# A change to a kernel

A Trainium2 kernel in Tile. Each change is traced through the code before it is run; then its result is given, and at the end why.

## The inputs

From the reference program:

~~~python
kernel_name = 'mk_adaln_ffn_d1_seqx_r4_c95fc1'
~~~

The reference program's inputs, by name, type and shape:

~~~text
x: float32 [32, 64, 1024]
itok_B_8_3872: int32 [32]
L0_cond_log_dt: float32 [64]
L0_cond_C: float32 [64, 64, 2]
L0_cond_log_A_real: float32 [64, 64]
L0_cond_A_imag: float32 [64, 64]
L0_cond_D: float32 [64]
L0_ffn_gate_qweight: int32 [128, 2752]
L0_ffn_gate_scales: float16 [8, 2752]
L0_ffn_gate_zeros: int32 [8, 344]
L0_ffn_up_qweight: int32 [128, 2752]
L0_ffn_up_scales: float16 [8, 2752]
L0_ffn_up_zeros: int32 [8, 344]
L0_ffn_down_qweight: int32 [344, 1024]
L0_ffn_down_scales: float16 [22, 1024]
L0_ffn_down_zeros: int32 [22, 128]
~~~

## The kernel

This version passes the check below. Parts that the changes do not touch are left out, as marked.

~~~python
from contextlib import ExitStack, nullcontext
import numpy as np
import concourse.bass as bass
import concourse.tile as tile
from concourse import mybir
from concourse._compat import with_exitstack
F32 = mybir.dt.float32
F16 = mybir.dt.float16
F8 = mybir.dt.float8e4
I32 = mybir.dt.int32
I8 = mybir.dt.int8
U8 = mybir.dt.uint8
AF = mybir.ActivationFunctionType
ALU = mybir.AluOpType
SIZE = {F32: 4, I32: 4, F16: 2}
PSUM = bass.MemoryType.PSUM
DRAM = bass.MemoryType.DRAM
B, H, L, N = 32, 64, 1024, 64
INTER = 2752
GH, GI = 8, 22
NT = 43
GU_CHUNKS = [(0, 512), (512, 512), (1024, 512), (1536, 512), (2048, 512), (2560, 192)]
KSCALE = 64.0
# ... lines 24 to 32 stand in the diff
LN2_LO = -2.12194440e-4
TWO_PI = 6.283185307179586
EXPM1 = (0.00139338, 0.00836325, 0.04166646, 0.16666577, 0.5, 1.0)
def split_bits(v, *bits):
    parts = []
    for b in bits:
        e = np.floor(np.log2(abs(v)))
        q = 2.0 ** (e - b + 1)
        p = np.floor(v / q) * q
        parts.append(float(p))
        v -= p
    return parts + [float(np.float32(v))]
C1, C2, C3 = split_bits(TWO_PI, 8, 8)
NCONST = 108
def shape_constants():
    c = np.zeros((128, NCONST), np.float32)
    c[:, 0:32] = np.arange(32)
    c[:, 32:64] = 32 * np.arange(32)
    c[:64, 64], c[64:, 64] = 0.0, -0.25
    c[:64, 65], c[64:, 65] = -0.25, 0.0
    c[:64, 66], c[64:, 66] = 2.0, -2.0
    c[:, 76] = 1.0
    c[:, 68:76] = np.arange(128)[:, None] + 128 * np.arange(8)[None, :]
    return c
def head_coefficients(nc, side, co, temp, prm, sgn, h0, nh):
    t = lambda n=1: temp([128, n, nh], F32) if n > 1 else temp([128, nh], F32)
    ts, tt, stt = nc.vector.tensor_scalar, nc.vector.tensor_tensor, nc.vector.scalar_tensor_tensor
    gt, gs = side.tensor_tensor, side.tensor_scalar
    hs = slice(h0, h0 + nh)
    wide = lambda a: a.unsqueeze(1).to_broadcast([128, 2, nh])
    def expm1_parts(x):
        n = x.shape[1] if len(x.shape) == 3 else 1
        k, r, q, p2 = t(n), t(n), t(n), t(n)
        ts(k, x, LOG2E, MAGIC, ALU.mult, ALU.add)
        ts(k, k, -MAGIC, None, ALU.add)
        stt(r, k, -LN2_HI, x, ALU.mult, ALU.add)
        stt(r, k, -LN2_LO, r, ALU.mult, ALU.add)
        ts(p2.bitcast(I32), k, 127.0, 8388608.0, ALU.add, ALU.mult)
        ts(q, r, EXPM1[0], None, ALU.mult)
        for c in EXPM1[1:]:
            stt(q, q, c, r, ALU.add, ALU.mult)
        return q, p2
    ex = t(2)
    ts(ex, prm[:, 0:2, hs], -87.0, 88.0, ALU.max, ALU.min)
    q, p2 = expm1_parts(ex)
    stt(ex, q, 1.0, p2, ALU.add, ALU.mult)
    ea, dt = ex[:, 0], ex[:, 1]
    aim, c2 = prm[:, 2, hs], prm[:, 3:5, hs]
    na, wh, wl = (co[k][:, hs] for k in ("na", "wh", "wl"))
    w, m = t(), t()
    stt(na, ea, -1.0, dt, ALU.mult, ALU.mult)
    tt(w, aim, dt, ALU.mult)
    yield
    ts(wh, w, 1.0 / TWO_PI, MAGIC / 8192.0, ALU.mult, ALU.add)
    ts(wh, wh, -MAGIC / 8192.0, None, ALU.add)
    stt(wl, wh, -C1, w, ALU.mult, ALU.add)
    stt(wl, wh, -C2, wl, ALU.mult, ALU.add)
    stt(wl, wh, -C3, wl, ALU.mult, ALU.add)
    ts(m, wh, MAGIC, -MAGIC, ALU.add, ALU.add)
    tt(wh, wh, m, ALU.subtract)
    ts(wl, wl, 1.0 / TWO_PI, None, ALU.mult)
    fr, sn, sh = t(), t(), t()
    tt(fr, wh, wl, ALU.add)
    ts(fr, fr, 0.5, -0.5, ALU.min, ALU.max)
    a2, m2, d, p, q2, wri, sd, wa, wb = t(), t(), t(), t(2), t(2), t(2), t(2), t(2), t(2)
    gt(a2, ea, ea, ALU.mult)
    gt(m2, aim, aim, ALU.mult)
    gt(d, a2, m2, ALU.add)
    gt(p, c2, wide(ea), ALU.mult)
    gt(q2, c2, wide(aim), ALU.mult)
    gt(wri[:, 0], q2[:, 1], p[:, 0], ALU.subtract)
    gt(wri[:, 1], q2[:, 0], p[:, 1], ALU.add)
    yield
    nc.scalar.activation(sh, fr, AF.Sin, scale=3.1415925)
    nc.scalar.activation(sn, fr, AF.Sin, scale=6.283185)
    nc.vector.reciprocal(d, d)
    gs(sd[:, 0], d, sgn, None, ALU.mult)
# ... lines 110 to 114 left out
    ts(x2, na, -87.0, None, ALU.max)
    q, p2 = expm1_parts(x2)
    em, e = t(), t()
    tt(em, q, p2, ALU.mult)
    stt(e, q, 1.0, p2, ALU.add, ALU.mult)
    stt(em, p2, -1.0, em, ALU.add, ALU.add)
    cm, n0, n1 = t(), t(), t()
    stt(cm, sh, -2.0, sh, ALU.mult, ALU.mult)
    stt(n0, cm, 1.0, em, ALU.add, ALU.mult)
    tt(n1, e, sn, ALU.mult)
    tt(n0, n0, cm, ALU.add)
    ab = co["ab"][:, :, hs]
    tt(wa, wa, wide(n0), ALU.mult)
    tt(wb, wb, wide(n1), ALU.mult)
    tt(ab[:, 0], wa[:, 0], wb[:, 0], ALU.add)
    tt(ab[:, 1], wa[:, 1], wb[:, 1], ALU.subtract)
    yield
def decay_tables(nc, pool, co, cst, h0):
    xd = pool.tile([128, 8, 64], F32, name=f"xd{h0 // 8}", bufs=1, tag=f"xd{h0 // 8 % 4}")
    for h in range(8):
        nc.scalar.activation(xd[:, h, :], cst[:, 0:64], AF.Exp, scale=co["na"][:, h0 + h:h0 + h + 1])
    return xd
def decay_tables_wide(nc, pool, co, cst, h0, nh):
    xd = pool.tile([128, nh, 64], F32, name=f"xw{nh}")
    for h in range(0, nh, 8):
        nc.gpsimd.tensor_tensor(
            xd[:, h:h + 8], co["na"][:, h0 + h:h0 + h + 8].unsqueeze(2).to_broadcast([128, 8, 64]),
            cst[:, 0:64].unsqueeze(1).to_broadcast([128, 8, 64]), ALU.mult)
    yield
    nc.scalar.activation(xd, xd, AF.Exp)
    yield [xd[:, h:h + 8] for h in range(0, nh, 8)]
def phase_tables(nc, side, pool, co, cst, h0, nh):
    ts, tt, stt = nc.vector.tensor_scalar, nc.vector.tensor_tensor, nc.vector.scalar_tensor_tensor
    hs = slice(h0, h0 + nh)
    idx = cst[:, 0:64].unsqueeze(1).to_broadcast([128, nh, 64])
    per = lambda a, n: a[:, hs].unsqueeze(2).to_broadcast([128, nh, n])
    t = lambda name, n: pool.tile([128, nh, n], F32, name=name)
    off1, off2 = cst[:, 64:65], cst[:, 65:66]
    ph, pl = t("ph", 64), t("pl", 64)
    tt(ph, per(co["wh"], 64), idx, ALU.mult)
    side.tensor_tensor(pl, per(co["wl"], 64), idx, ALU.mult)
    r1, r2 = t("r1", 64), t("r2", 32)
    ts(r1, ph, off1, MAGIC, ALU.add, ALU.add)
    ts(r2, ph[:, :, 32:], off2, MAGIC, ALU.add, ALU.add)
    stt(r1, r1, MAGIC, ph, ALU.subtract, ALU.subtract)
    stt(r2, r2, MAGIC, ph[:, :, 32:], ALU.subtract, ALU.subtract)
    stt(r1, r1, off1, pl, ALU.subtract, ALU.subtract)
    stt(r2, r2, off2, pl[:, :, 32:], ALU.subtract, ALU.subtract)
    for r in (r1, r2):
        nc.scalar.activation(r, r, AF.Sin, scale=3.1415925)
    for r in (r1, r2):
        sq_op = nc.scalar.activation(r, r, AF.Square, scale=1.4142135623730951)
    return r1, r2, sq_op
def kernel_factors(nc, pool, co, xd, s1, s2, h0, nh):
    tt, stt = nc.vector.tensor_tensor, nc.vector.scalar_tensor_tensor
    per = lambda a: a[:, h0:h0 + nh].unsqueeze(2).to_broadcast([128, nh, 32])
    t = lambda name: pool.tile([128, 8, 32], F32, name=name, bufs=2)[:, :nh, :]
    e1, e2 = t("e1t"), t("e2t")
    stt(e2, s1[:, :, :32], 1.0, xd[:, :, :32], ALU.subtract, ALU.mult)
    stt(e1, s1[:, :, 32:], 1.0, per(co["ab"][:, 0]), ALU.subtract, ALU.mult)
    stt(s2, s2, 1.0, per(co["ab"][:, 1]), ALU.subtract, ALU.mult)
    tt(e1, e1, s2, ALU.add)
    last = tt(e1, e1, xd[:, :, 32:], ALU.mult)
    return e1, e2, last
class ScratchPool:
    def __init__(self, take):
        self.take = take
    def tile(self, shape, dtype, name):
        return self.take(shape, dtype, name)
class Core:
    def __init__(self, ctx, tc, io):
        self.tc, self.nc, self.io = tc, tc.nc, io
        pool = lambda name, **k: ctx.enter_context(tc.tile_pool(name=name, **k))
        self.keep = pool("keep", bufs=1)
        self.cv = pool("cv", bufs=2)
        self.fw = pool("fw", bufs=2)
# ... lines 191 to 211 stand in the diff
    def dve(self, ns):
        self.lag = max(-LAG_LIMIT, min(LAG_LIMIT, self.lag + ns))
# ... lines 214 to 220 stand in the diff
                n *= d
            size = n * SIZE[dt] // 2
            for sp in spaces:
                if sp[1] + size <= sp[0].shape[1]:
                    v = sp[0][:shape[0], sp[1]:sp[1] + size].bitcast(dt)
                    sp[1] += size
                    if len(shape) == 3:
                        v = v.rearrange("p (a b) -> p a b", b=shape[2])
                    return v
            raise ValueError(name)
        return take
    def after(self, key):
        return self.tc.issue_after(self.marks[key]) if key in self.marks else nullcontext()
    def mark(self, key, inst):
        self.marks[key] = inst.ins
    def load_params(self, take):
        nc, io = self.nc, self.io
        self.prm = take([128, 5, H], F32)
        nc.sync.dma_start(self.prm, io["prm"])
        self.cst = self.keep.tile([128, NCONST], F32, name="cst")
        nc.sync.dma_start(self.cst, io["cst"])
    def load_small(self):
        nc, io, take = self.nc, self.io, self.take
        self.lens = take([128, B], I32)
        nc.sync.dma_start(self.lens, io["lens"])
        self.sgu = take([128, NT, GH], F16)
        nc.sync.dma_start(self.sgu, io["sgu"])
        self.sdn = take([128, GH, GI], F16)
        nc.sync.dma_start(self.sdn, io["sdn"])
    def masks(self):
        nc = self.nc
        lf = self.take([128, B], F32)
        nc.vector.tensor_copy(lf, self.lens)
        self.mask = self.keep.tile([128, 8, B], F32, name="mask")
        nc.vector.tensor_tensor(
            self.mask,
            self.cst[:, 68:76].unsqueeze(2).to_broadcast([128, 8, B]),
            lf.unsqueeze(1).to_broadcast([128, 8, B]),
            ALU.is_lt,
        )
        nc.vector.tensor_scalar(self.mask, self.mask, 1.0 / KSCALE, None, ALU.mult)
    def scale_ratios(self, s16, nt, g, name, last_factor):
        nc, keep = self.nc, self.keep
        ratio = keep.tile([128, nt, g - 1], F32, name=name + "r")
        last = keep.tile([128, nt], F32, name=name + "l")
        s, z = self.take([128, nt, g], F32), self.take([128, nt, g], F32)
        nc.scalar.copy(s, s16)
        for t0, t1, p0, p1, f in last_factor:
            nc.scalar.mul(last[p0:p1, t0:t1], s[p0:p1, t0:t1, g - 1], f)
        nc.vector.tensor_scalar(z, s, 0.0, 2.0 ** -60, ALU.is_equal, ALU.mult)
        nc.vector.tensor_tensor(s, s, z, ALU.add)
        for t0 in range(0, nt, 11):
            t1 = min(nt, t0 + 11)
            nc.vector.reciprocal(z[:, t0:t1], s[:, t0:t1])
        nc.vector.tensor_tensor(ratio, s[:, :, : g - 1], z[:, :, 1:], ALU.mult)
# ... lines 276 to 283 stand in the diff
                             skip_group_check=True)
        kb = pool.tile([32, 2, 8, 32], F16, name="kb", bufs=2)[:, :, :nh, :]
        nc.scalar.activation(kb[:, 0], q, AF.Copy, scale=KSCALE)
        nc.vector.scalar_tensor_tensor(kb[:, 1], q, KSCALE, kb[:, 0], ALU.mult, ALU.subtract)
        for k in range(2):
            nc.sync.dma_start(self.kpad[h0:h0 + nh, k, 128:].rearrange("h (a b) -> a h b", b=32), kb[:, k])
        self.known.update(range(h0, h0 + nh))
    def taps(self, pool, h0):
        if h0 // 16 not in self.dm:
            dm = pool.tile([1, 16, 32], F32, name="dm") if h0 != 16 else self.take([1, 16, 32], F32)
            self.nc.sync.dma_start(dm, self.io["dpad"][:, h0:h0 + 16, :])
# ... lines 295 to 341 stand in the diff
        u = self.cv.tile([128, 8, 4, B], F32, name="u", bufs=1)
        nc.sync.dma_start(u, src)
        uh = self.cv.tile([128, 8, 4, B], F16, name="uh")
        ul = self.cv.tile([128, 8, 4, B], F16, name="ul")
        nc.vector.tensor_copy(uh, u)
        self.dve(600)
# ... lines 348 to 355 stand in the diff
        self.nc.sync.dma_start(
            t0, bass.AP(self.kpad.tensor, self.kpad.offset + h * 2304 + 1, ap=[[1, 128], [1152, 2], [1, L]])
        )
        return t0
# ... lines 360 to 377 stand in the diff
                    q[:, d:, h % 2, :], t0[:, lw, 128 * d:128 * d + 128], uu[:, 0:8 - d, h % 4, :],
                    start=(d == 0 and k == 0 and h % 2 == 0), stop=(d == 7 and k == 2 and h % 2 == 1),
                    skip_group_check=True,
                )
# ... lines 382 to 395 stand in the diff
    def conv(self, blk):
        for h in range(16):
            yield from self.conv_head(16 * blk + h)
    def unpack(self, src, zsrc, dst, rows, w):
        nc, up = self.nc, self.up
        ts = nc.vector.tensor_scalar
        p = up.tile([128, 512], I32, name="upk_p")[:rows, :w]
        nc.sync.dma_start(p, src)
# ... lines 404 to 410 stand in the diff
        ts(a[:, 0], p, LOW_NIBBLES, None, ALU.bitwise_and)
        ts(a[:, 1], p, 4, LOW_NIBBLES, ALU.logical_shift_right, ALU.bitwise_and)
        self.dve(UNPACK_SPLIT_NS * w / 512)
        yield
        minus = z.bitcast(I8)
        for j in range(8):
            q = a[:, j % 2].bitcast(U8).rearrange("p (c e b) -> p e c b", e=2, b=4)[:, :, :, j // 2]
            out = m[:, j, :].rearrange("p (c e) -> p e c", e=2)
            nc.vector.tensor_tensor(out, q, minus, ALU.add, saturate=False)
            self.dve(UNPACK_NIBBLE_NS * w / 512)
            if j % 2 == 1 and j < 7:
                yield
        nc.sync.dma_start(dst.rearrange("(r j) w -> r j w", j=8), m)
    def unpack_gu(self, which, w0, w):
        md = self.dram.tile([L, w], F8, name=f"m{which}{w0}")
        yield from self.unpack(
            self.io["qgu"][which, :, w0:w0 + w], self.io["zgu"][which, :, w0 // 8:(w0 + w) // 8], md, 128, w)
        load = lambda d, a, b: self.nc.sync.dma_start(d, md[:, a:b].rearrange("(g p) w -> p g w", p=128))
        full = min(w, 2688 - w0)
        load(self.wgu[which][w0 // 512], 0, full)
        if full < w:
            load(self.wmix[:, :, 64 * which:64 * which + 64], full, w)
    def unpack_dn(self, i, w0, w):
        rows = (128, 128, 88)[i]
        md = self.dram.tile([rows * 8, w], F8, name=f"md{i}_{w0}")
        yield from self.unpack(
            self.io["qdn"][128 * i:128 * i + rows, w0:w0 + w],
            self.io["zdn"][128 * i:128 * i + rows, w0 // 8:(w0 + w) // 8], md, rows, w)
        ng = rows * 8 // 128
        wd = self.wd[i][w0 // 512]
        self.nc.sync.dma_start(wd[:, 0:ng], md[:ng * 128, :].rearrange("(g p) w -> p g w", p=128))
# ... lines 442 to 550 stand in the diff
    def drain(gens):
        for u, ahead in zip(gens, gens[2:] + [None, None]):
            for n, _ in enumerate(u):
                if n == 1 and ahead is not None:
# ... lines 555 to 563 stand in the diff
    c.load_params(take)
    zero = take([H, 2, 128], F16)
    nc.gpsimd.memset(zero, 0.0)
    warm = take([128, 1], F32)
    nc.vector.memset(warm, 0.0)
    nc.scalar.activation(warm, warm, AF.Exp)
    co = c.co = {k: keep.tile([128, H], F32, name=k) for k in ("wh", "wl", "na")}
    co["ab"] = keep.tile([128, 2, H], F32, name="ab")
    steps = head_coefficients(nc, nc.vector, co, take, c.prm, c.cst[:, 66:67], 0, 32)
# ... lines 573 to 583 stand in the diff
    tables = ScratchPool(take)
# ... lines 585 to 653 stand in the diff
    A = np.asarray
    xt = A(x).transpose(2, 1, 0)
    C = A(L0_cond_C)
    log_dt = np.broadcast_to(A(L0_cond_log_dt)[None, :], (N, H))
    prm = np.stack([A(L0_cond_log_A_real).T, log_dt, A(L0_cond_A_imag).T, C[:, :, 0].T, C[:, :, 1].T], 1)
    dpad = np.zeros((1, H, 32), np.float32)
    dpad[0, :, 0] = A(L0_cond_D)
    gs, us, ds = A(L0_ffn_gate_scales), A(L0_ffn_up_scales), A(L0_ffn_down_scales)
    cols = np.concatenate([gs[:, :2688], us[:, :2688], gs[:, 2688:], us[:, 2688:]], 1)
    zgu = np.stack([A(L0_ffn_gate_zeros), A(L0_ffn_up_zeros)], 0)
    io = {
        "xT": xt,
        "xF": xt.reshape(8, 128, H, B)[:, ::-1].reshape(L, H, B),
        "prm": np.concatenate([prm, prm], 0),
        "cst": shape_constants(),
        "dpad": dpad,
        "lens": np.broadcast_to(A(itok_B_8_3872)[None, :], (128, B)),
        "sgu": cols.reshape(GH, NT, 128).transpose(2, 1, 0),
        "sdn": ds.reshape(GI, 8, 128).transpose(2, 1, 0),
        "zgu": np.repeat(zgu, 16, 1),
        "zdn": np.repeat(A(L0_ffn_down_zeros), 16, 0),
        "qgu": np.stack([A(L0_ffn_gate_qweight), A(L0_ffn_up_qweight)], 0),
        "qdn": A(L0_ffn_down_qweight),
    }
    return {k: np.ascontiguousarray(v) for k, v in io.items()}
def kernel(**inputs):
    import concourse.bacc as bacc
    from concourse.bass_utils import run_bass_kernel_spmd
    arrays = layout(**inputs)
    nc = bacc.Bacc("TRN2", target_bir_lowering=False, num_devices=1)
    io = {k: nc.dram_tensor(k, v.shape, mybir.dt.from_np(v.dtype), kind="ExternalInput").ap()
          for k, v in arrays.items()}
    io["out"] = nc.dram_tensor("out", (L, H * B), F32, kind="ExternalOutput").ap()
    with tile.TileContext(nc) as tc:
        tile_ssm_ffn(tc, io)
    r = run_bass_kernel_spmd(nc, [arrays], core_ids=[0])
    out = r.results[0]["out"].reshape(L, H, B)
    return np.ascontiguousarray(out.transpose(2, 1, 0))
~~~

## The check

Each version is built for the chip and then run in the instruction-level simulator with its race detector on. The run must end, and the outputs must be finite and agree with the reference within bounds. A version can fail by a data race, a semaphore race, a deadlock, NaN or inf, wrong values, a read of memory that it has not written, or a refusal by the build. The simulator fills memory that was never written with NaN and refuses most reads of bytes that still belong to an earlier tile. Tile gives a tile its slot at its first write; tiles of one tag take their slots in the order in which the code first writes them, while other ready work may be reordered; a deadlock over slots is found when the kernel is built.

## Change 1, to the kernel above

~~~diff
--- before.py
+++ after.py
@@ -24,9 +24,8 @@
 MAGIC = 12582912.0
 LOW_NIBBLES = 0x0F0F0F0F
 UNPACK_SPLIT_NS, UNPACK_NIBBLE_NS = 900, 600
-UNPACK_RATE, CONV1_RATE = 0.25, 0.4
-GU_SIDE_RATES, DN_SIDE_RATE = {1: 0.2, 2: 0.15}, 1.0
-CHAIN_LEAD = 1.34
+UNPACK_RATE, LATE_RATE = 0.3, 1.8
+CHAIN_LEAD = 2.0
 LAG_LIMIT = 3000.0
 LOG2E = 1.4426950408889634
 LN2_HI = 0.693359375
@@ -191,21 +190,22 @@
         self.up_stack = ctx.enter_context(ExitStack())
         self.up = self.up_stack.enter_context(tc.tile_pool(name="up", bufs=2, side="right"))
         self.dram = pool("dram", bufs=1, space=DRAM)
-        self.ps_ch = pool("ps_ch", bufs=6, space=PSUM)
-        self.ps_cv = pool("ps_cv", bufs=2, space=PSUM)
+        self.ps = pool("ps", bufs=4, space=PSUM)
         self.lag = 0.0
         self.kpad = self.dram.tile([H, 2, 1152], F16, name="kpad")
         self.dm, self.known = {}, set()
         self.marks = {}
-        self.sg, self.t0, self.us = {}, {}, {}
+        self.sg, self.t0, self.us, self.raw = {}, {}, {}, {}
         keep = self.keep
         self.wgu = [[keep.tile([128, GH, min(w, 2688 - w0)], F8, name=f"w{which}{w0}") for w0, w in GU_CHUNKS]
                     for which in range(2)]
         self.wmix = keep.tile([128, GH, 128], F8, name="wmix")
         self.x = [[keep.tile([128, 8, 512], F16, name=f"x{k}{b}") for k in "hl"] for b in range(2)]
-        self.ih = keep.tile([128, 21, 512], F16, name="ih")
-        self.il = keep.tile([128, 21, 512], F16, name="il")
-        self.ic = keep.tile([128, 512], F16, name="ic")
+        self.ihl = keep.tile([128, 21, 2, 512], F16, name="ihl")
+        self.ic = [keep.tile([128, 512], F16, name=f"ic{b}") for b in range(2)]
+        self.spill = self.dram.tile([21, 128, 2, 512], F16, name="spill")
+    def psum(self, name):
+        return self.ps.tile([128, 2, 512], F32, name=name, tag="ch")
     def pool_first(self, out, a, b, op):
         with self.tc.high_priority(offset=300):
             self.nc.gpsimd.tensor_tensor(out, a, b, op)
@@ -214,7 +214,8 @@
     def act(self, ns):
         self.lag = max(-LAG_LIMIT, min(LAG_LIMIT, self.lag - ns))
     def scratch(self, tiles):
-        spaces = [[t.rearrange("p g t -> p (g t)"), 0] for t in tiles]
+        spaces = [[t.rearrange("p g t -> p (g t)") if len(t.shape) == 3 else t.rearrange("p g k t -> p (g k t)"), 0]
+                  for t in tiles]
         def take(shape, dt, name=None):
             n = 1
             for d in shape[1:]:
@@ -276,8 +277,7 @@
         return ratio, last
     def make_kernel(self, pool, e1, e2, h0, nh):
         nc = self.nc
-        bank = dict(pool=self.ps_ch, tag="ch") if h0 < 16 else dict(pool=self.ps_cv, tag="cv")
-        q = bank["pool"].tile([32, 8, 32], F32, name="kq", tag=bank["tag"])[:, :nh, :]
+        q = self.psum("kq")[:32, 0, :32 * nh].rearrange("p (h n) -> p h n", n=32)
         nc.tensor.matmul(q, self.cst[0:1, 76:108], self.dm[h0 // 16][:, h0 % 16:h0 % 16 + nh], start=True, stop=False, skip_group_check=True)
         for h in range(nh):
             nc.tensor.matmul(q[:, h, :], e1[:, h, :], e2[:, h, :], start=False, stop=(h == nh - 1),
@@ -295,47 +295,54 @@
             self.dm[h0 // 16] = dm
     def group(self, pool, h0, nh, xd, tables=None):
         nc, co = self.nc, self.co
-        side = nc.vector if h0 < 16 else nc.gpsimd
+        side = nc.vector if h0 < 32 else nc.gpsimd
         self.taps(pool, h0)
-        with self.after({16: ("y", 4), 24: ("y", 7)}.get(h0)):
-            s1, s2, sq_op = phase_tables(nc, side, tables or pool, co, self.cst, h0, nh)
-        self.mark(f"sq{h0}", sq_op)
-        self.dve(2000)
+        s1, s2, sq_op = phase_tables(nc, side, tables or pool, co, self.cst, h0, nh)
+        self.mark(("sq", h0), sq_op)
+        self.dve(3900)
+        self.act(3000)
         yield
         e1, e2, last = kernel_factors(nc, pool, co, xd[:, h0 % 8:h0 % 8 + nh], s1, s2, h0, nh)
         self.mark(("e", h0), last)
-        self.dve(1000)
+        self.dve(2100)
         self.factors = e1, e2
         yield
         self.make_kernel(pool, e1, e2, h0, nh)
         yield
-    def groups(self, pool, starts):
-        if len(starts) == 4:
-            steps = decay_tables_wide(self.nc, pool, self.co, self.cst, starts[0], 32)
-            next(steps)
-            for _ in range(4):
-                yield
-            with self.after("act"):
-                xds = next(steps)
-        else:
-            with self.after("sq8"):
-                xds = [decay_tables(self.nc, pool, self.co, self.cst, h0) for h0 in starts]
+    def groups(self, pool, tables, starts):
+        steps = decay_tables_wide(self.nc, tables, self.co, self.cst, starts[0], 8 * len(starts))
+        next(steps)
+        for _ in range(4):
+            yield
+        with self.after("act"):
+            xds = next(steps)
         self.act(2000 * len(xds))
         yield
         for h0, xd in zip(starts, xds):
             yield from self.group(pool, h0, 8, xd)
-    def conv_fetch(self, h0):
-        src = self.io["xF"][:, h0:h0 + 4, :].rearrange("(c p) h b -> p c h b", p=128)
-        cut = lambda d: self.take([128, 8, 4 * B], d).rearrange("p c (h b) -> p c h b", b=B)
-        u, uh, ul = cut(F32), cut(F16), cut(F16)
-        self.nc.sync.dma_start(u, src)
-        return u, uh, ul
-    def conv_split(self, u, uh, ul):
-        with self.after("sq4"):
+    def conv_fetch(self, k):
+        src = self.io["xF"][:, 4 * k:4 * k + 4, :].rearrange("(c p) h b -> p c h b", p=128)
+        if k < 4:
+            self.raw[k] = [self.take([128, 32 * B], d) for d in (F32, F16, F16)]
+            raw = self.raw[k]
+        else:
+            raw = [self.raw[k - 4][0]]
+        u = [r.rearrange("p (c h b) -> p c h b", h=4, b=B) for r in raw]
+        self.nc.sync.dma_start(u[0], src)
+        if k >= 4:
+            u += [self.cv.tile([128, 8, 4, B], F16, name=n) for n in ("uh", "ul")]
+        self.us[k] = u
+    def conv_split(self, k, after):
+        u, uh, ul = self.us[k]
+        with self.after(after and ("sq", after)):
             self.nc.scalar.copy(uh, u)
-        with self.after(("e", 4)):
-            self.nc.vector.tensor_tensor(ul, u, uh, ALU.subtract)
-        return uh, ul
+        self.act(1000)
+        with self.after(after and ("e", after)):
+            if k < 4:
+                self.nc.vector.tensor_tensor(ul, u, uh, ALU.subtract)
+            else:
+                self.pool_first(ul, u, uh, ALU.subtract)
+        self.us[k] = uh, ul
     def conv_load(self, h0):
         nc = self.nc
         src = self.io["xF"][:, h0:h0 + 4, :].rearrange("(c p) h b -> p c h b", p=128)
@@ -348,8 +355,8 @@
         self.pool_first(ul, u, uh, ALU.subtract)
         return uh, ul
     def toeplitz(self, h):
-        if h < 8 or 11 <= h < 16:
-            j = h if h < 8 else h - 9
+        j = h % 11
+        if h < 32 and j < 8:
             t0 = self.wgu[j % 2][1 + j // 2].rearrange("p g w -> p (g w)").bitcast(F16).rearrange("p (k l) -> p k l", k=2)
         else:
             t0 = self.cv.tile([128, 2, L], F16, name="t0", bufs=3)
@@ -360,18 +367,17 @@
     def conv_head(self, hh):
         nc = self.nc
         h = hh % 16
-        for k in (hh, hh + 1):
-            if k // 4 not in self.us and k // 16 == hh // 16:
+        for k in range(hh, hh + 4):
+            if hh >= 32 and k // 4 not in self.us and k // 16 == hh // 16:
                 self.us[k // 4] = self.conv_load(4 * (k // 4))
-        for k in range(hh, hh + (5 if hh < 16 else 3)):
-            if k not in self.t0 and k // 16 == hh // 16 and k in self.known:
+        for k in range(hh, hh + (9 if hh < 32 else 3)):
+            if k not in self.t0 and k // 32 == hh // 32 and k in self.known:
                 self.t0[k] = self.toeplitz(k)
         uh, ul = self.us[hh // 4]
         t0 = self.t0[hh]
-        if h % 2 == 0:
-            bank, tag = (self.ps_ch, "ch") if hh < 16 else (self.ps_cv, "cv")
-            self.cq = bank.tile([128, 8, 2, B], F32, name="cq", tag=tag)
-        q = self.cq
+        if h % 4 == 0:
+            self.cq = self.psum("cq").rearrange("p k (c h b) -> p k c h b", h=2, b=B)
+        q = self.cq[:, h % 4 // 2]
         for d in range(8):
             for k, (lw, uu) in enumerate(((0, uh), (0, ul), (1, uh))):
                 nc.tensor.matmul(
@@ -382,14 +388,13 @@
             yield
         if h % 2 == 1:
             ts = slice(32 * (h - 1), 32 * (h + 1))
-            y = self.ys.pop(0) if hh < 16 else self.cv.tile([128, 8, 2, B], F32, name="y", bufs=1)
+            y = self.cv.tile([128, 8, 2, B], F32, name="y", bufs=2)
             yv = y.rearrange("p g h b -> p g (h b)")
             xh, xl = self.x[hh // 16 % 2]
             with self.tc.high_priority(offset=100), nullcontext():
-                self.mark(("y", hh // 2), nc.vector.tensor_tensor(
-                    y, q, self.mask.unsqueeze(2).to_broadcast([128, 8, 2, B]), ALU.mult))
+                nc.vector.tensor_tensor(y, q, self.mask.unsqueeze(2).to_broadcast([128, 8, 2, B]), ALU.mult)
                 nc.scalar.copy(xh[:, :, ts], yv)
-                split = nc.vector if hh == 15 else nc.gpsimd
+                split = nc.vector if hh % 32 == 31 else nc.gpsimd
                 split.tensor_tensor(xl[:, :, ts], yv, xh[:, :, ts], ALU.subtract)
             self.dve(660)
             self.act(570)
@@ -404,7 +409,7 @@
         z = up.tile([128, 2, 64], I32, name="upk_z")[:rows, :, :w // 8]
         nc.sync.dma_start(z[:, 0], zsrc)
         yield
-        a = up.tile([128, 2, 512], I32, name="upk_a")[:rows, :, :w]
+        a = up.tile([128, 2, 512], I32, name="upk_a", bufs=1)[:rows, :, :w]
         m = up.tile([128, 8, 512], F8, name="upk_m")[:rows, :, :w]
         ts(z[:, 1], z[:, 0], 4, None, ALU.logical_shift_right)
         ts(z, z, LOW_NIBBLES, -1, ALU.bitwise_and, ALU.bitwise_xor)
@@ -442,109 +447,117 @@
         if i == 2:
             for half in range(2):
                 self.nc.sync.dma_start(wd[64 * half:64 * half + 64, 5], md[640:704, :])
-    def rescale(self, q, col):
+    def rescale(self, q, col, n=1):
         if self.lag <= 0:
-            self.dve(660)
+            self.dve(130 + 535 * n)
             self.nc.vector.tensor_scalar(q, q, col, None, ALU.mult)
         else:
-            self.act(580)
+            self.act(220 + 370 * n)
             self.mark("act", self.nc.scalar.activation(q, q, AF.Copy, scale=col))
-    def gu_chain(self, ct, blk):
+    def gu_chain(self, ct):
         nc = self.nc
-        q = self.ps_ch.tile([128, 512], F32, name="chq", tag="ch")
-        xh, xl = self.x[blk % 2]
+        q = self.psum("chq")
         cols = slice(128 * (ct % 21 % 4), 128 * (ct % 21 % 4) + 128)
         for g in range(GH):
             lw = self.wmix[:, g] if ct == 42 else self.wgu[ct // 21][ct % 21 // 4][:, g, cols]
-            nc.tensor.matmul(q, lw, xh[:, g, :], start=(g == 0), stop=False, skip_group_check=True)
-            nc.tensor.matmul(q, lw, xl[:, g, :], start=False, stop=(g == GH - 1), skip_group_check=True)
+            for b, (xh, xl) in enumerate(self.x):
+                nc.tensor.matmul(q[:, b], lw, xh[:, g, :], start=(g == 0), stop=False, skip_group_check=True)
+                nc.tensor.matmul(q[:, b], lw, xl[:, g, :], start=False, stop=(g == GH - 1), skip_group_check=True)
             if g < GH - 1:
-                self.rescale(q, self.rgu[:, ct, g:g + 1])
+                self.rescale(q, self.rgu[:, ct, g:g + 1], 2)
                 yield
         last = self.lgu[:, ct:ct + 1]
         if ct < 21:
-            sg = self.fw.tile([128, 512], F32, name="sg", tag="sg", bufs=3)
+            sg = self.fw.tile([128, 2, 512], F32, name="sg", tag="sg", bufs=2)
             nc.scalar.activation(sg, q, AF.Silu, scale=last)
-            self.act(580)
+            self.act(1000)
             self.sg[ct] = sg
         elif ct < 42:
             i = ct - 21
-            v = self.fw.tile([128, 512], F32, name="v", bufs=2)
+            v = self.fw.tile([128, 2, 512], F32, name="v", bufs=1)
+            spill = self.fw.tile([128, 2, 512], F16, name="spill", bufs=1)
             nc.vector.scalar_tensor_tensor(v, q, last, self.sg.pop(i), ALU.mult, ALU.mult)
-            nc.scalar.copy(self.ih[:, i, :], v)
-            self.dve(660)
-            self.act(520)
-            self.pool_first(self.il[:, i, :], v, self.ih[:, i, :], ALU.subtract)
+            self.dve(1200)
+            for b, hl in enumerate((self.ihl[:, i], spill)):
+                nc.scalar.copy(hl[:, 0], v[:, b])
+                self.act(520)
+                self.pool_first(hl[:, 1], v[:, b], hl[:, 0], ALU.subtract)
+            nc.sync.dma_start(self.spill[i], spill)
         else:
-            sg = self.fw.tile([128, 512], F32, name="sg", tag="sg", bufs=3)
-            v = self.fw.tile([128, 512], F32, name="v", bufs=2)
-            a, b = slice(0, 64), slice(64, 128)
-            nc.scalar.activation(sg[b], q[a], AF.Silu, scale=last[a])
-            nc.vector.scalar_tensor_tensor(v[b], q[b], last[b], sg[b], ALU.mult, ALU.mult)
-            nc.scalar.copy(self.ic[b], v[b])
-            nc.vector.tensor_tensor(self.ic[a], v[b], self.ic[b], ALU.subtract)
-        yield
-    def dn_chain(self, nt, blk):
+            sg = self.fw.tile([128, 2, 512], F32, name="sg", tag="sg", bufs=2)
+            v = self.fw.tile([128, 2, 512], F32, name="v", bufs=1)
+            lo, hi = slice(0, 64), slice(64, 128)
+            nc.scalar.activation(sg[hi], q[lo], AF.Silu, scale=last[lo])
+            nc.vector.scalar_tensor_tensor(v[hi], q[hi], last[hi], sg[hi], ALU.mult, ALU.mult)
+            for b, ic in enumerate(self.ic):
+                nc.scalar.copy(ic[hi], v[hi, b])
+                nc.vector.tensor_tensor(ic[lo], v[hi, b], ic[hi], ALU.subtract)
+        yield
+    def dn_chain(self, n0, blk):
         nc = self.nc
-        q = self.ps_ch.tile([128, 512], F32, name="chq", tag="ch")
+        q = self.psum("chq")
         for g in range(GI):
-            lw = self.wd[g // 8][nt // 4][:, g % 8, 128 * (nt % 4):128 * (nt % 4) + 128]
+            for k in range(2):
+                nt = n0 + k
+                lw = self.wd[g // 8][nt // 4][:, g % 8, 128 * (nt % 4):128 * (nt % 4) + 128]
+                if g < 21:
+                    nc.tensor.matmul(q[:, k], lw, self.ihl[:, g, 0], start=(g == 0), stop=False, skip_group_check=True)
+                    nc.tensor.matmul(q[:, k], lw, self.ihl[:, g, 1], start=False, stop=False, skip_group_check=True)
+                    self.rescale(q[:, k], self.rdn[:, nt, g:g + 1])
+                else:
+                    nc.tensor.matmul(q[:, k], lw, self.ic[blk % 2], start=False, stop=True, skip_group_check=True)
             if g < 21:
-                nc.tensor.matmul(q, lw, self.ih[:, g, :], start=(g == 0), stop=False, skip_group_check=True)
-                nc.tensor.matmul(q, lw, self.il[:, g, :], start=False, stop=False, skip_group_check=True)
-                self.rescale(q, self.rdn[:, nt, g:g + 1])
+                if n0 == 6 and blk % 2 == 0:
+                    nc.sync.dma_start(self.ihl[:, g], self.spill[g])
                 yield
-            else:
-                nc.tensor.matmul(q, lw, self.ic, start=False, stop=True, skip_group_check=True)
-        rows, cols = slice(128 * nt, 128 * nt + 128), slice(512 * blk, 512 * blk + 512)
-        xr = self.res[nt] if blk == 3 else self.residual(self.fw, nt, blk)
-        o = self.fw.tile([128, 512], F16, name="o", bufs=2)
-        self.act(580)
-        for part in ((slice(0, 256), slice(256, 512)) if (blk, nt) == (3, 7) else (slice(0, 512),)):
-            nc.scalar.activation(o[:, part], q[:, part], AF.Copy, scale=self.ldn[:, nt:nt + 1])
-            (nc.gpsimd if blk < 3 else nc.vector).tensor_tensor(xr[:, part], xr[:, part], o[:, part], ALU.add)
-        nc.sync.dma_start(self.io["out"][rows, cols], xr)
-        yield
-    def residual(self, pool, nt, blk):
-        rows, cols = slice(128 * nt, 128 * nt + 128), slice(512 * blk, 512 * blk + 512)
-        xr = pool([128, 512], F32) if callable(pool) else pool.tile([128, 512], F32, name="xr", tag="sg", bufs=3)
-        self.nc.sync.dma_start(xr, self.io["xT"].rearrange("l h b -> l (h b)")[rows, cols])
+        rows, cols = slice(128 * n0, 128 * n0 + 256), slice(512 * blk, 512 * blk + 512)
+        xr = self.res[n0 // 2] if blk == 3 else self.residual(self.fw, n0, blk)
+        o = self.fw.tile([128, 2, 512], F16, name="o", bufs=1)
+        for k in range(2):
+            self.act(580)
+            nc.scalar.activation(o[:, k], q[:, k], AF.Copy, scale=self.ldn[:, n0 + k:n0 + k + 1])
+            (nc.gpsimd if blk < 3 else nc.vector).tensor_tensor(xr[:, k], xr[:, k], o[:, k], ALU.add)
+        nc.sync.dma_start(self.io["out"][rows, cols].rearrange("(k p) t -> p k t", p=128), xr)
+        yield
+    def residual(self, pool, n0, blk):
+        rows, cols = slice(128 * n0, 128 * n0 + 256), slice(512 * blk, 512 * blk + 512)
+        xr = pool([128, 2, 512], F32) if callable(pool) else pool.tile([128, 2, 512], F32, name="xr", tag="sg", bufs=2)
+        self.nc.sync.dma_start(
+            xr, self.io["xT"].rearrange("l h b -> l (h b)")[rows, cols].rearrange("(k p) t -> p k t", p=128))
         return xr
 def roll(items, width, sides, lead):
     items, active, clock = list(items), [], 0
-    credit = {}
+    stage, credit = -1, {}
     def begin():
+        nonlocal stage
         item = items.pop(0)
-        for key in sides:
-            if item[0] == "gu" and item[1] == key[1] + 1:
-                for side, _ in sides[key]:
-                    for _ in side:
-                        pass
+        if item[0] != stage:
+            for side, _ in sides.get(stage, ()):
+                for _ in side if stage in (0, 2) else ():
+                    pass
+            stage = item[0]
         active.append(item)
         return item
     def room():
-        return items and len(active) < width(items[0])
+        return items and len(active) < width(items[0][0])
     while items or active:
         while room() and clock >= lead * len(active):
             begin()
         for c in list(active):
-            kind, blk, gen = c
             try:
-                next(gen)
+                next(c[1])
             except StopIteration:
                 active.remove(c)
                 if room():
-                    next(begin()[2])
-            if kind == "dn" and any(a[0] == "gu" and a[1] == blk for a in active):
-                continue
-            for side, rate in sides.get((kind, blk), ()):
+                    next(begin()[1])
+            for side, rate in sides.get(stage, ()):
                 credit[side] = credit.get(side, 0.0) + rate
                 while credit[side] >= 1:
                     credit[side] -= 1
                     next(side, None)
         clock += 1
 @with_exitstack
-def tile_ssm_ffn(ctx, tc, io, blocks=4):
+def tile_ssm_ffn(ctx, tc, io):
     nc = tc.nc
     c = Core(ctx, tc, io)
     keep = c.keep
@@ -555,9 +568,9 @@
                     next(ahead)
                 yield
     unpacks = ([c.unpack_gu(which, w0, w) for w0, w in GU_CHUNKS for which in range(2)]
-               + [c.unpack_dn(i, w0, 512) for i in range(3) for w0 in (0, 512)])
+               + [c.unpack_dn(i, w0, 512) for w0 in (0, 512) for i in range(3)])
     unpack_it = drain(unpacks)
-    c.take = c.scratch([c.ih, c.il])
+    c.take = c.scratch([c.ihl])
     kg_stack = ExitStack()
     kg = kg_stack.enter_context(tc.tile_pool(name="kg", bufs=1))
     take = c.scratch(c.x[1])
@@ -573,11 +586,14 @@
     next(steps)
     c.taps(kg, 0)
     c.load_small()
-    loads = [c.conv_fetch(4 * k) for k in range(2)]
+    for k in range(2):
+        c.conv_fetch(k)
     nc.sync.dma_start(c.kpad[:, :, 0:128], zero)
     next(unpacks[0])
     next(unpacks[1])
-    loads += [c.conv_fetch(4 * k) for k in range(2, 4)]
+    for k in range(2, 4):
+        c.conv_fetch(k)
+    c.taps(kg, 16)
     xd = [decay_tables(nc, kg, co, c.cst, h0) for h0 in (0, 8)]
     next(steps)
     next(steps)
@@ -585,69 +601,85 @@
     def busy(n):
         e1, e2 = (e.rearrange("p h n -> p (h n)") for e in c.factors)
         for _ in range(n):
-            wq = c.ps_ch.tile([128, 128], F32, name="wq", tag="ch")
-            nc.tensor.matmul(wq, e1, e2, start=True, stop=True)
-    for k, (h0, nh) in enumerate(((0, 4), (4, 4), (8, 8))):
-        for _ in c.group(kg, h0, nh, xd[h0 // 8], tables if nh == 4 else None):
+            nc.tensor.matmul(c.psum("wq")[:, 0, :128], e1, e2, start=True, stop=True)
+    g8 = c.group(kg, 8, 8, xd[1])
+    for k, h0 in enumerate((0, 4)):
+        for _ in c.group(kg, h0, 4, xd[0], tables):
             pass
-        for h in range(h0, min(h0 + nh, 11)):
+        for h in range(h0, h0 + 4):
             c.t0[h] = c.toeplitz(h)
-        if k < 2:
-            busy(8 - 4 * k)
-            c.us[k] = c.conv_split(*loads[k])
-    c.taps(kg, 16)
+        busy(8 - 4 * k)
+        c.conv_split(k, h0)
+    next(g8)
+    next(g8)
     c.masks()
-    c.us[2] = c.conv_split(*loads[2])
-    c.us[3] = c.conv_split(*loads[3])
+    with c.after(("sq", 8)):
+        xd += [decay_tables(nc, kg, co, c.cst, h0) for h0 in (16, 24)]
     tc.no_sync_barrier()
-    take = c.scratch(c.x[1])
-    ys = [take([128, 8, 2 * B], F32).rearrange("p c (h b) -> p c h b", b=B) for _ in range(8)]
-    c.ys = ys
-    second = c.groups(kg, (16, 24))
+    g16, g24 = (c.group(kg, h0, 8, xd[h0 // 8]) for h0 in (16, 24))
     def ratios_gu():
         c.rgu, c.lgu = c.scale_ratios(c.sgu, NT, GH, "gu", [
             (0, 21, 0, 128, 1.0), (21, 42, 0, 128, 0.0625), (42, 43, 0, 64, 1.0), (42, 43, 64, 128, 0.0625)])
     def ratios_dn():
         c.rdn, c.ldn = c.scale_ratios(c.sdn, GH, GI, "dn", [(0, 8, 0, 128, 16.0)])
-    events = {"U": lambda: next(unpack_it, None), "R": ratios_gu, "D": ratios_dn}
-    for i, _ in enumerate(c.conv(0)):
-        for e in ("" if i % 8 else "UR" if i == 56 else "UD" if i == 120 else "U"):
-            events[e]()
-    def middle():
-        yield from second
-        kg_stack.close()
-        wdp = ctx.enter_context(tc.tile_pool(name="wdp", bufs=1))
-        c.wd = [[wdp.tile([128, (8, 8, 6)[i], 512], F8, name=f"wd{i}{half}") for half in range(2)] for i in range(3)]
-        yield from c.conv(1)
-    def late_groups():
+    def both(f, *ks):
+        def run():
+            for k in ks:
+                f(k)
+        return run
+    unpack = lambda: next(unpack_it, None)
+    events = {
+        7: [lambda: next(g16)],
+        15: [lambda: next(g8), both(lambda k: c.conv_split(k, 8), 2, 3), lambda: next(g16), lambda: next(g24)],
+        31: [lambda: next(g24)],
+        47: [lambda: next(g16), both(c.conv_fetch, 4, 5)],
+        71: [both(lambda k: c.conv_split(k, None), 4)],
+        79: [lambda: next(g24)],
+        87: [both(c.conv_fetch, 6, 7)],
+        103: [both(lambda k: c.conv_split(k, None), 5)],
+        128: [ratios_gu],
+        159: [both(lambda k: c.conv_split(k, None), 6)],
+        191: [both(lambda k: c.conv_split(k, None), 7)],
+        200: [ratios_dn],
+    }
+    def first_convs():
+        for blk in range(2):
+            yield from c.conv(blk)
+    for i, _ in enumerate(first_convs()):
+        for e in events.get(i, ()):
+            e()
+        if i > 31 and i % 8 == 0:
+            unpack()
+    kg_stack.close()
+    wdp = ctx.enter_context(tc.tile_pool(name="wdp", bufs=1))
+    c.wd = [[wdp.tile([128, (8, 8, 6)[i], 512], F8, name=f"wd{i}{half}") for half in range(2)] for i in range(3)]
+    def late():
         c.up_stack.close()
         with tc.tile_pool(name="kg2", bufs=1, side="right") as kg2:
             take = c.scratch(c.x[0])
             c.prm = take([128, 5, H], F32)
             nc.sync.dma_start(c.prm, io["prm"])
             yield from head_coefficients(nc, nc.gpsimd, co, take, c.prm, c.cst[:, 66:67], 32, 32)
-            yield from c.groups(kg2, (32, 40, 48, 56))
-        if blocks > 2:
-            yield from c.conv(2)
+            yield from c.groups(kg2, ScratchPool(take), (32, 40, 48, 56))
+        for blk in (2, 3):
+            yield from c.conv(blk)
+    def residuals():
+        take = c.scratch(c.x[0])
+        c.res = [c.residual(take, n0, 3) for n0 in (0, 2, 4, 6)]
+        yield
     order = []
     for i in range(21):
         order += [i, 21 + i]
     order.append(42)
     items = []
-    sides = {("gu", 0): [(unpack_it, UNPACK_RATE), (middle(), CONV1_RATE)], ("dn", 0): [(unpack_it, UNPACK_RATE)]}
-    def last_conv():
-        yield from c.conv(3)
-        take = c.scratch(c.x[0])
-        c.res = [c.residual(take, nt, 3) for nt in range(8)]
-    later = {1: late_groups(), 2: last_conv()}
-    for blk, side in later.items():
-        if blk + 1 < blocks:
-            sides[("gu", blk)], sides[("dn", blk)] = [(side, GU_SIDE_RATES[blk])], [(side, DN_SIDE_RATE)]
-    for blk in range(blocks):
-        items += [("gu", blk, c.gu_chain(ct, blk)) for ct in order]
-        items += [("dn", blk, c.dn_chain(nt, blk)) for nt in range(8)]
-    c.lag = -LAG_LIMIT
-    roll(items, lambda item: 4 if item[:2] == ("dn", blocks - 1) else 6, sides, CHAIN_LEAD)
+    late_it = late()
+    sides = {0: [(unpack_it, UNPACK_RATE)], 1: [(late_it, LATE_RATE)], 2: [(late_it, LATE_RATE)], 4: [(residuals(), 1.0)]}
+    for s in (0, 3):
+        items += [(s, c.gu_chain(ct)) for ct in order]
+        for k in (1, 2):
+            items += [(s + k, c.dn_chain(n0, 2 * (s // 3) + k - 1)) for n0 in (0, 2, 4, 6)]
+    c.lag = 0.0
+    roll(items, lambda stage: {0: 4, 1: 3, 2: 3, 3: 4, 4: 4, 5: 4}[stage], sides, CHAIN_LEAD)
 def layout(x, itok_B_8_3872, L0_cond_log_dt, L0_cond_C, L0_cond_log_A_real, L0_cond_A_imag, L0_cond_D,
            L0_ffn_gate_qweight, L0_ffn_gate_scales, L0_ffn_gate_zeros, L0_ffn_up_qweight, L0_ffn_up_scales,
            L0_ffn_up_zeros, L0_ffn_down_qweight, L0_ffn_down_scales, L0_ffn_down_zeros):
~~~

### Trace

1. Hunks in order.
- Constants: new rates, CHAIN_LEAD 2.0.
- `Core.__init__`: one PSUM pool `ps`, 4 slots of [128,2,512] F32; `ihl` replaces `ih`/`il`; `ic` doubled; DRAM `spill`; `scratch` accepts 4-D tiles.
- `make_kernel`: `kq` becomes a slice of a two-bank tile.
- `group`/`groups`: changed side engine, marks and scratch pools.
- `conv_fetch`/`conv_split`: indexed by k, with F32 staging reused for k≥4.
- `toeplitz`: `j = h % 11`; `wgu` chunks 1..4 hold taps for all h<32.
- `conv_head`: lookahead of 9; `cq` per four heads; `y` has bufs 2.
- `unpack`: `upk_a` bufs 1.
- Chains: gu handles two blocks, dn two output tiles, with the spill reload.
- `roll`: stages; the test for active gu chains is gone.
- Driver: convs 0 and 1 up front with an events table; `late`, `residuals`.

2. PSUM. A tile is 2·512·4 = 4096 B = 2 banks; 4 slots fill the 8 banks. Each matmul output of the chains and the convolutions has at most 512 columns in one bank: `q[:, b]`, `q[:, k]`, or `self.cq[:, h % 4 // 2]`. Each bank's group opens with its own `start` (g==0, or d==0, k==0 on an even head). The odd head of a pair uses its own columns with no start: its bits were cleared by the even head's, so it overwrites first, as the Trainium skill's PSUM page describes. Sound.

3. Does the scratch over `ihl` hold? Capacity is 21·2·512 = 21504 F16 elements. Takes: lens 64, sgu 344, sdn 176, dm 1024, lf 64, gu ratios 2·688, dn ratios 2·352, four fetches 4·4096 = 16384. Sum is 20136, which fits.

4. Are the `us` entries ready? The conv loop yields inside `for d`, so 8 per head and 256 in all. Head 16 begins at i=128 and us[4] is split at 71; head 20 at 160, split at 103; head 24 at 192, split at 159; head 28 at 224, split at 191. The `uh`/`ul` pair for k=6 takes us[4]'s slot after head 19's last matmul at i=159. Refetching 4,5 at 47 and 6,7 at 87 follows the splits of 0..3. Closed by the events table.

5. Kernel factors. g8 makes `known` 8..15 at i=15; head 8 starts at 64. g16 reaches `make_kernel` at 47, g24 at 79. Their `e1t`/`e2t` slots, 2 each, are allocated in group order 0,4,8,16,24. At i=31 group 24 takes group 8's slot, whose reader was issued at i=15. No slot cycle.

6. Who owns the `wgu` bytes while taps live there? For h<32 with j<8 the destination is `self.wgu[j % 2][1 + j // 2]`. Thus j=0, meaning heads 0, 11 and 22, uses `wgu[0][1]`. Size: 8·512 F8 = 4096 B = 2·1024 F16, correct. With lookahead `range(hh, hh + 9)`, t0[22] is fetched at hh=14, about i=112 (it is known since i=47), and head 22 reads it at i=176..183.

7. When does unpacking write that tile? An unpack generator has 5 yields: after the loads, after the split, and after j=1, 3, 5. One is consumed ahead, by `next(unpacks[0])`/`[1]` or by `next(ahead)` in `drain`. Each unit therefore gives 4 drain yields, and unit k finishes on step 4k+5. Steps occur at `i > 31 and i % 8 == 0`: step s at i = 24+8s. Unit 2 is `unpack_gu(0, 512, 512)`, as the list order is w0 then which. It finishes on step 13, i=128. Its `load(self.wgu[which][w0 // 512], 0, full)` then writes all of `wgu[0][1]`.

8. So the code order is: taps of head 22 into `wgu[0][1]` (i≈112), weights into `wgu[0][1]` (i=128), matmuls of head 22 reading `self.t0[22]` (i≥176). Could t0[22] be refetched? No: `if k not in self.t0` blocks it. Does Tile reorder this to something right? It keeps WAW and RAW on the same tile, so head 22 reads weights. The same happens to unit 3 (step 17, i=160, `wgu[1][1]`, j=1, head 23 at i=184) and to unit 4 (step 21, i=192, `wgu[0][2]`, j=2, head 24 read from i=192: its first part is issued before the event, the rest after).

9. Did the earlier schedule avoid this? It mapped heads 11..15 to j=2..6, chunks 2 and up, and of the chunks that hold taps only chunk 1 gate was written by its 16 steps. Its later heads used `cv` tiles. That protection is what the new `j` mapping drops.

10. What values result? The bytes are fp8 of small integers (nibble minus zero point, magnitude at most about 16), so a high byte reaches about 0x58. As F16 its exponent is below all ones: finite, up to about 10². The tile is fully written and is the same tile, so neither the NaN fill nor the stale-tile refusal fires. Head 22's convolution output is grossly wrong, then feeds the FFN and the outputs.

11. `roll` next. On the first stage-1 item, `stage` becomes 1 while two gu chains are still active (width 4 to 3, begun when two remain). With phases 2 clocks apart, the youngest has traced g 0..4. `late` advances 1.8 per chain step, roughly 5 steps a clock. `c.scratch(c.x[0])` then gives `xw32`, 32·64 F32 = 4096 elements, which does not fit behind `prm` in `x[0][0]` and takes all of `x[0][1]`. The removed `continue` had held this back. The last gu chain's reads of `xl` at g=6,7 therefore probably follow that overwrite: a second corruption, also finite or at least ordered.

12. PSUM slots in stages 1 and 2: three chains plus one `cq` or `kq` make 4; the first writes follow code order and each holder can finish. The spill reload of `ihl[:, g]` is issued by chain n0=6, the youngest, after its own reads of g; older chains are ahead. Both close.

13. Build matters. Silu, scalar and vector operands start at partitions 0 or 64, in PSUM or SBUF, and GpSimd gets only SBUF (`v`, `xr`, `o`). SBUF growth is a few KiB by the visible tags; the full total is in part left out.

14. Weighing: the overwrite of taps at i=128, 160 and 192 is certain on every schedule, ordered by Tile, finite and silent. The `x[0]` overwrite comes later and adds to it. Neither is a race, since both are ordered accesses of one tile. The forecast is finite outputs that disagree with the reference.

Verdict before the run: it gives wrong values (chance of passing: 4 in 100).

### Result

The version produced NaN or inf.

~~~text
NonfiniteError: xl0_87 has 1172 nan elements, 1.788330078125%
~~~

## Trying a fix

Step 11 found it: 1172 of 65536 elements (128 x 512) is one `xl[:, g, :]` operand of `xl0`, holding F32 bytes of `xw32`. The dropped `continue` must return, also for stage 4's `residuals`. Steps 6 to 8's tap overwrite needs later unpacking.

~~~diff
--- before.py
+++ after.py
@@ -551,4 +551,6 @@
                 if room():
                     next(begin()[1])
+            if stage % 3 == 1 and any(a[0] < stage for a in active):
+                continue
             for side, rate in sides.get(stage, ()):
                 credit[side] = credit.get(side, 0.0) + rate
@@ -649,5 +651,5 @@
         for e in events.get(i, ()):
             e()
-        if i > 31 and i % 8 == 0:
+        if i > 95 and i % 8 == 0:
             unpack()
     kg_stack.close()
~~~

Sides of stages 1 and 4 now wait until every gu chain is traced. Unpack step s falls at i = 88 + 8s: `wgu[0][1]` is loaded at 192, `wgu[1][1]` at 224, after heads 22 and 23 end at 183 and 191. Twenty steps remain before stage 0; rate 0.3 over eight credits a chain still readies chunk 2 before chain 16. The risk left is a second fault past the old stop. Chance of passing: 77 in 100.

The patched version passed the check.

The run confirms that the two hunks together pass; neither ran alone, so the tap hunk is not proven separately, and the patched version was not run on a chip. The patch cures both overwrites by changing the traced order. It gives up the overlap of `late()` with the last gu chains, and eight unpack steps, at i = 32 to 88, move behind the early convolutions. The taps could instead be mended in `toeplitz`, by another placement of heads 22 to 24. The `continue` of the patch is not the dropped one returned: the dropped one skipped the sides for "dn" chains alone, while the patch skips them for every chain. The dropped one was also not what kept `x[0]` safe.

## Why change 1 failed

Tile keeps the order in which the code traces a read and an overwrite of one tile. Scratch over `c.x[0]` is therefore right only after the last reader has been traced. Before the change this held because `late_groups()` was a side of block 1 alone, whose "gu" chains read `x[1]`. The "gu" chains of block 0, which read `x[0]`, had all been traced by then. Change 1 makes every "gu" chain read both `x[0]` and `x[1]`, and starts `late()` with the first "dn" chain, while two "gu" chains are still active. A chip would be harmed too: the wrong data is ordered in the program.

The trace in hindsight. Step 11 found this overwrite but closed it with "also finite or at least ordered". It assumed finiteness without decoding the bytes: low F32 halves, read as F16, hit exponent 31 freely, in about 1/32 of arbitrary halves. Its count was also a little off: the youngest chain stands at g 3 when stage 1 begins, and the visible yields of `head_coefficients` put the `xw32` write just after its g 4, so its reads at g 5 to 7 follow the write. The next older chain's read at g 7 follows it too. The step passed over `xh0`: the coefficients' scratch lies there, and `wri`, which falls in `xh[:, 4]`, is written before the youngest chain's g 4 is traced. Its sentence that the removed `continue` had held this back is false: `late_groups()` was also a side of the "gu" chains of block 1, which that test never skipped. The step also missed that `residuals()` takes all of `c.x[0]` in stage 4 while stage-3 chains are still active, a fault of the same kind.

Step 14 then ranked the tap overwrite as the deciding fault. That fault goes elsewhere: heads 16 to 31 write `self.x[hh // 16 % 2]`, which is `x[1]`, so it does not account for NaN in `xl0`. Step 10's estimate that F8 small-integer bytes read as F16 stay finite holds, and steps 6 to 8 recount correctly for heads 22 and 23. Step 1's "all h<32" is too wide: heads with `j` from 8 to 10 keep their taps in `cv` tiles. What the tap fault alone would give was not run. In the patched version unit 4's step 21 also falls after the conv loop, so head 24 keeps its taps.

To carry over. When a scheduling change lets scratch reuse begin while earlier readers of the same bytes are still to be traced, the reuse is wrong. To foresee how it will show, decode what those readers get: arbitrary F32 bytes read as F16 can contain NaNs, so an ordered overwrite need not end in merely wrong finite values.
